# Causal depthwise convolution moved from VectorE/GpSimd taps to banded TensorE matmuls with DVE block transposes, with new window loads, a DRAM-built coefficient table and a three-slot x1 ring sharing memory with W_ih

A Trainium2 kernel in raw Bass, reviewed for correctness before it was run.

## The reference

~~~python
import numpy as np
import jax
import jax.numpy as jnp
def _softmax(x, axis=-1):
    return jax.nn.softmax(x, axis=axis)
def _gelu(x):
    return jax.nn.gelu(x, approximate=True)
def _silu(x):
    return jax.nn.silu(x)
def _sigmoid(x):
    return jax.nn.sigmoid(x)
def _layernorm(x, axis=-1, eps=1e-05):
    m = jnp.mean(x, axis=axis, keepdims=True)
    v = jnp.var(x, axis=axis, keepdims=True)
    return (x - m) / jnp.sqrt(v + eps)
def _scatter_add(tgt, idx, src, axis=0):
    return tgt.at[idx].add(src)
def _segment_sum(src, seg, n):
    return jax.ops.segment_sum(src, seg, n)
kernel_name = 'mk_cond_resid_d2_seqx_r4_ea204d'
def setup_inputs(seed: int=0):
    np.random.seed(seed)
    _w = jnp.asarray
    def _rec_inputs():
        import jax
        import jax.numpy as jnp
        _rk = jax.random.key(seed)
        x = -0.000125 + 0.9999 * jax.random.normal(jax.random.fold_in(_rk, 1), (16, 256, 512), jnp.float32)
        _lenS = 256 - jax.random.randint(jax.random.fold_in(_rk, 7), (16,), 0, max(1, 256 // 4) + 1, jnp.int32)
        _lenS2 = 256 - jax.random.randint(jax.random.fold_in(_rk, 8), (16,), 0, max(1, 256 // 4) + 1, jnp.int32)
        cond_2048 = 0.000782532 + 0.100527 * jax.random.normal(jax.random.fold_in(_rk, 11), (16, 512), jnp.float32)
        return (x, cond_2048)
    x, cond_2048 = _rec_inputs()
    def _L0_cond_setup():
        import jax, jax.numpy as jnp
        import numpy as np
        key = jax.random.key(seed)
        k1, k2 = jax.random.split(key)
        B, T, C, K = (4, 1024, 512, 4)
        x = jax.random.normal(k1, (B, T, C), dtype=jnp.float32)
        w = jax.random.normal(k2, (K, 1, C), dtype=jnp.float32) * 0.1
        return {'x': x, 'w': w}
    _L0_cond_all = _L0_cond_setup()
    _L0_cond_in = {k: v for k, v in _L0_cond_all.items() if k in ()}
    del _L0_cond_all
    def _L1_cond_setup():
        import jax, jax.numpy as jnp
        import numpy as np
        B, T, D = (16, 128, 512)
        key = jax.random.key(seed)
        k0, k1, k2, k3 = jax.random.split(key, 4)
        scale = 1.0 / np.sqrt(D)
        return {'initial_state': jax.random.normal(k0, (B, D), jnp.float32), 'inputs': jax.random.normal(k1, (B, T, D), jnp.float32), 'W_ih': jax.random.normal(k2, (D, 3 * D), jnp.float32) * scale, 'W_hh': jax.random.normal(k3, (D, 3 * D), jnp.float32) * scale, 'b_ih': jnp.zeros((3 * D,), jnp.float32), 'b_hh': jnp.zeros((3 * D,), jnp.float32)}
    _L1_cond_all = _L1_cond_setup()
    _L1_cond_in = {k: v for k, v in _L1_cond_all.items() if k in ('W_ih', 'W_hh', 'b_ih', 'b_hh')}
    del _L1_cond_all
    return {'x': x, 'cond_2048': cond_2048, 'L1_cond_W_ih': _L1_cond_in['W_ih'], 'L1_cond_W_hh': _L1_cond_in['W_hh'], 'L1_cond_b_ih': _L1_cond_in['b_ih'], 'L1_cond_b_hh': _L1_cond_in['b_hh']}
def reference(x, cond_2048, L1_cond_W_ih, L1_cond_W_hh, L1_cond_b_ih, L1_cond_b_hh):
    import jax
    import jax.numpy as jnp
    def _L0_cond_ref(x, w):
        import jax, jax.numpy as jnp
        import numpy as np
        K = w.shape[0]
        C = x.shape[-1]
        y = jax.lax.conv_general_dilated(x, w, window_strides=(1,), padding=[(K - 1, 0)], dimension_numbers=('NHC', 'HIO', 'NHC'), feature_group_count=C)
        return y
    def _L1_cond_ref(initial_state, inputs, W_ih, W_hh, b_ih, b_hh):
        import jax, jax.numpy as jnp
        import numpy as np
        B, T, D = (16, 128, 512)
        def cell(h, x):
            gi = x @ W_ih + b_ih
            gh = h @ W_hh + b_hh
            i_r, i_z, i_n = jnp.split(gi, 3, axis=-1)
            h_r, h_z, h_n = jnp.split(gh, 3, axis=-1)
            r = jax.nn.sigmoid(i_r + h_r)
            z = jax.nn.sigmoid(i_z + h_z)
            n = jnp.tanh(i_n + r * h_n)
            h_new = (1.0 - z) * n + z * h
            return (h_new, h_new)
        xs = jnp.swapaxes(inputs, 0, 1)
        _, hs = jax.lax.scan(cell, initial_state, xs)
        return jnp.swapaxes(hs, 0, 1)
    x = x + _L0_cond_ref(x, cond_2048[:, None, :])
    x = x + _L1_cond_ref(cond_2048, x, L1_cond_W_ih, L1_cond_W_hh, L1_cond_b_ih, L1_cond_b_hh)
    return x
_drawn_inputs = setup_inputs
def setup_inputs(seed=0):
    import zlib
    import numpy as np
    out = dict(_drawn_inputs(seed))
    spreads = {'L1_cond_b_ih': (0.0, 0.1), 'L1_cond_b_hh': (0.0, 0.1)}
    factors = {}
    for name, (base, spread) in spreads.items():
        noise = np.random.default_rng([zlib.crc32(name.encode()), seed]).standard_normal(out[name].shape)
        drawn = base * np.exp(spread * noise) if base else spread * noise
        out[name] = jnp.asarray(drawn.astype(out[name].dtype))
    for name, factor in factors.items():
        out[name] = (out[name] * factor).astype(out[name].dtype)
    return out
~~~

## The kernel before

This version passed the check below.

~~~python
import concourse.bass as bass
from concourse import mybir
from contextlib import ExitStack
F32 = mybir.dt.float32
F32R = mybir.dt.float32r
ALU = mybir.AluOpType
ACT = mybir.ActivationFunctionType
P = 128
J, C, D = 4, 4, 32
B, T, F = 16, 256, 512
K = 16
R, Z, N = 0, 1, 2
CB = C * B
H = 2
CH = C // H
HB = CH * B
BLOCKS = [8, 8] + [16] * 15
STARTS = [sum(BLOCKS[:k]) for k in range(len(BLOCKS))]
NB = len(BLOCKS)
TB = max(BLOCKS)
LAP = 128
WARM = 60
WHOLE = 2
FIRST = 2
HELPED = 3
PROD = 4
AHEAD = 5
RING = 4
def build(nc, x, cond, w_ih, w_hh, b_ih, b_hh, out):
    assert sum(BLOCKS) == T and J * D == P
    ctx = ExitStack()
    with ctx:
        def sb(name, shape, dt=F32):
            return ctx.enter_context(nc.sbuf_tensor(name, shape, dt))
        def pb(name):
            return ctx.enter_context(nc.psum_tensor(name, [P, 512], F32))
        def sem(name):
            return ctx.enter_context(nc.semaphore(name))
        xs = sb("xs", [P, C, (K - 1 + LAP) * B])
        x1 = sb("x1", [P, RING, C, TB * B])
        xhi, xlo = (sb(n, [P, 2, C, TB * B], F32R) for n in ("xhi", "xlo"))
        whi, wlo = (sb(n, [P, C, 3 * C * P], F32R) for n in ("whi", "wlo"))
        wih = sb("wih", [P, C, 3 * C * P])
        whh = sb("whh", [P, C, 3 * F])
        prod = sb("prod", [P, PROD, TB * B])
        cnd = sb("cnd", [P, C, B])
        bih = sb("bih", [P, 3 * C])
        bhh = sb("bhh", [P, 3 * C])
        bsum = sb("bsum", [P, 3 * C])
        bhn = sb("bhn", [P, C, B])
        gates = sb("gates", [P, 2, TB, 4 * CB])
        rz = sb("rz", [P, H, 2, HB, 2])
        an = sb("an", [P, H, HB, 2])
        zcp = sb("zcp", [P, H, HB, 2])
        nzh = sb("nzh", [P, H, HB, 2])
        hp = sb("hp", [P, 2, CB, 2])
        gt = sb("gt", [P, H, 3 * CH, D])
        arg = sb("arg", [P, H, 2 * HB])
        zeros = sb("zeros", [P, 512], mybir.dt.bfloat16)
        pg = [pb(f"pg{f}") for f in range(H)]
        pgi = [pb(f"pgi{i}") for i in range(2)]
        pwarm = pb("pwarm")
        s_wih = [sem(f"s_wih{c}") for c in range(C)]
        s_whh = sem("s_whh")
        s_small = sem("s_small")
        s_xl = [sem(f"s_xl{k}") for k in range(NB)]
        s_out = [sem(f"s_out{k}") for k in range(NB)]
        s_init = sem("s_init")
        s_bias = sem("s_bias")
        s_cv = sem("s_cv")
        s_pr = sem("s_pr")
        s_pa = sem("s_pa")
        s_xhi = sem("s_xhi")
        s_xlo = sem("s_xlo")
        s_whi = sem("s_whi")
        s_wlo = sem("s_wlo")
        s_gi = sem("s_gi")
        s_ev = sem("s_ev")
        def halves(name):
            return [sem(f"{name}{f}") for f in range(H)]
        s_gh = halves("s_gh")
        s_trz = halves("s_trz")
        s_tn = halves("s_tn")
        s_u = halves("s_u")
        s_hn = halves("s_hn")
        s_rz = halves("s_rz")
        s_zc = halves("s_zc")
        s_zh = halves("s_zh")
        s_an = halves("s_an")
        s_n = halves("s_n")
        s_h = halves("s_h")
        s_o = sem("s_o")
        block = ctx.enter_context(nc.Block())
        def h_of(t, f=None):
            return hp[:, (t + 1) % 2, slice(None) if f is None else slice(f * HB, (f + 1) * HB), 1]
        def gi(k, i, f):
            return gates[:, k % 2, i, f * 2 * HB:(f + 1) * 2 * HB]
        def gin(k, i, a, n):
            at = 2 * CB + 2 * a
            if isinstance(i, slice):
                return gates[:, k % 2, i, at:at + 2 * n].rearrange("p t (n s) -> p t n s", s=2)
            return gates[:, k % 2, i, at:at + 2 * n].rearrange("p (n s) -> p n s", s=2)
        def pairs(a):
            return a.rearrange("p n s -> p (n s)")
        step_of = [(k, t - STARTS[k]) for k in range(NB) for t in range(STARTS[k], STARTS[k] + BLOCKS[k])]
        def conv_ops(k):
            if k < HELPED:
                return [(tap, c) for tap in range(K) for c in range(C - 1)]
            return [(tap, c) for two in (0, 2) for tap in range(K) for c in (two, two + 1)]
        CONVOLVED = [sum(len(conv_ops(m)) for m in range(k + 1)) for k in range(NB)]
        NU = 3 * C
        def share(total, window, t):
            a, b = window
            return range(total * min(max(t - a, 0), b - a) // (b - a), total * min(max(t + 1 - a, 0), b - a) // (b - a))
        CONV = {2: (0, 7), 3: (7, 15)} | {k: (STARTS[k] - 2 * TB, STARTS[k] - TB - 2) for k in range(4, NB)}
        SPLIT = {2: (7, 7, 7, 7), 3: (11, 12, 15, 15)}
        SPLIT |= {k: tuple(STARTS[k] - TB + d for d in (-8, -7, -2, -1)) for k in range(4, NB)}
        PRODUCT = {1: (0, STARTS[1]), 2: (8, STARTS[2])} | {k: (STARTS[k] - TB, STARTS[k]) for k in range(3, NB)}
        def parts(k):
            return 1 if k < WHOLE else 3
        def units_done(k, t):
            per = C * parts(k)
            return [q // per for q in share(NU * per, PRODUCT[k], t) if q % per == per - 1]
        @block.sync
        def _(sp):
            def store(k):
                a, n = STARTS[k], BLOCKS[k]
                sp.wait_ge(s_o, a + n)
                sp.dma_start(out[:, :, a * B:(a + n) * B], x1[:, k % RING, :, 0:n * B]).then_inc(s_out[k], 16)
            sp.dma_start(cnd[:, :, :], cond).then_inc(s_small, 16)
            sp.dma_start(bih[:, :], b_ih).then_inc(s_small, 16)
            sp.dma_start(bhh[:, :], b_hh).then_inc(s_small, 16)
            for k in range(NB):
                a, n = STARTS[k], BLOCKS[k]
                if k == 2:
                    sp.wait_ge(s_whh, 16)
                if a >= LAP:
                    sp.wait_ge(s_cv, CONVOLVED[STARTS.index(a - LAP + n)])
                before = K - 1 if a == LAP else 0
                at = K - 1 + a % LAP
                sp.dma_start(xs[:, :, (at - before) * B:(at + n) * B],
                             x[:, :, (a - before) * B:(a + n) * B]).then_inc(s_xl[k], 16)
                if k >= AHEAD:
                    store(k - AHEAD)
            for k in range(NB - AHEAD, NB):
                store(k)
            for k in range(NB):
                sp.wait_ge(s_out[k], 16)
        @block.gpsimd
        def _(pool):
            pool.memset(zeros[:, :], 0.0).then_inc(s_init, 1)
            pool.memset(xs[:, :, 0:(K - 1) * B], 0.0).then_inc(s_init, 1)
            pool.memset(rz[:, :, :, :, :], 0.0).then_inc(s_init, 1)
            pool.memset(zcp[:, :, :, :], 0.0).then_inc(s_init, 1)
            def xlo_of(k, c):
                pool.wait_ge(s_xhi, C * (k - WHOLE) + c + 1)
                n = BLOCKS[k] * B
                pool.tensor_tensor(xlo[:, k % 2, c, 0:n], x1[:, k % RING, c, 0:n],
                                   xhi[:, k % 2, c, 0:n].bitcast(F32), ALU.subtract).then_inc(s_xlo, 1)
            def wlo_of(q):
                c, at = q // 2, slice(q % 2 * 3 * F // 2, (q % 2 + 1) * 3 * F // 2)
                pool.wait_ge(s_whi, c + 1)
                pool.tensor_tensor(wlo[:, c, at], wih[:, c, at], whi[:, c, at].bitcast(F32),
                                   ALU.subtract).then_inc(s_wlo, 1)
            def add_tap(k, tap):
                v, a, n = K * k + tap, STARTS[k], BLOCKS[k]
                o = x1[:, k % RING, C - 1, 0:n * B]
                pool.wait_ge(s_pr, v + 1)
                if tap:
                    pool.wait_ge(s_pa, v)
                else:
                    pool.wait_ge(s_xl[k], 16)
                pool.tensor_tensor(o, o if tap else xs[:, C - 1, (K - 1 + a) * B:(K - 1 + a + n) * B],
                                   prod[:, v % PROD, 0:n * B], ALU.add).then_inc(s_pa, 1)
            for tap in range(K):
                add_tap(0, tap)
            wlo_of(0)
            wlo_of(1)
            for tap in range(K):
                add_tap(1, tap)
            def add_out(t):
                k, i = step_of[t]
                for f in range(H):
                    pool.wait_ge(s_h[f], t + 2)
                o = x1[:, k % RING, :, i * B:(i + 1) * B]
                pool.tensor_tensor(o, o, h_of(t).rearrange("p (c b) -> p c b", c=C), ALU.add).then_inc(s_o, 1)
            for t in range(T):
                for f in range(H):
                    pool.wait_ge(s_rz[f], t + 1)
                    pool.wait_ge(s_h[f], t + 1)
                    pool.tensor_tensor(nzh[:, f, :, 1], rz[:, f, 1, :, 1], h_of(t - 1, f),
                                       ALU.mult).then_inc(s_zh[f], 1)
                    if f == 0 and t:
                        add_out(t - 1)
                if t < 2 * C - 2:
                    wlo_of(2 + t)
                for m in range(FIRST, HELPED):
                    for tap in share(K, CONV[m], t):
                        add_tap(m, tap)
                for m, steps in SPLIT.items():
                    for c in range(C):
                        if t == steps[c]:
                            xlo_of(m, c)
            add_out(T - 1)
        @block.tensor
        def _(pe):
            def product(k, q):
                n = BLOCKS[k] * B
                m = parts(k)
                u, c, part = q // (m * C), q // m % C, q % m
                v = NU * k + u
                if c == part == 0 and v >= 2:
                    pe.wait_ge(s_ev, v - 1)
                o = pgi[v % 2][:, 0:n]
                flags = {"start": c == part == 0, "stop": c == C - 1 and part == m - 1}
                if k < WHOLE:
                    if q == 0:
                        pe.wait_ge(s_cv, CONVOLVED[k])
                        pe.wait_ge(s_pa, K * (k + 1))
                    ins = pe.matmul(o, wih[:, c, u * P:(u + 1) * P], x1[:, k % RING, c, 0:n], **flags)
                else:
                    if q == 0:
                        pe.wait_ge(s_xlo, C * (k - WHOLE + 1))
                        pe.wait_ge(s_wlo, 2 * C)
                    w, xx = ((wlo, xhi), (whi, xlo), (whi, xhi))[part]
                    ins = pe.matmul(o, w[:, c, u * P:(u + 1) * P], xx[:, k % 2, c, 0:n], **flags)
                if flags["stop"]:
                    ins.then_inc(s_gi, 1)
            pe.wait_ge(s_init, 1)
            for _ in range(WARM):
                pe.matmul(pwarm[:, :], zeros[:, 0:P], zeros[:, :], start=True, stop=True)
            for c in range(C):
                pe.wait_ge(s_wih[c], 16)
            for q in range(NU * C):
                product(0, q)
            def recur(f, c):
                for j in range(J):
                    m = pe.matmul(pg[f][D * j:D * j + B, 0:3 * CH * D].rearrange("p (g n) -> p g n", g=3),
                                  hp[:, t % 2, B * c:B * (c + 1), 1],
                                  whh[:, c, :].rearrange("p (g j f n) -> p j f g n", g=3, j=J, f=H)[:, j, f],
                                  start=c == 0, stop=c == C - 1)
                return m
            pe.wait_ge(s_whh, 16)
            pe.wait_ge(s_bias, 10)
            for t in range(T):
                pe.wait_ge(s_h[0], t + 1)
                recur(0, 0)
                recur(0, 1)
                recur(1, 0)
                pe.wait_ge(s_h[1], t + 1)
                recur(0, 2)
                recur(0, 3).then_inc(s_gh[0], 1)
                recur(1, 1)
                recur(1, 2)
                recur(1, 3).then_inc(s_gh[1], 1)
                k, _ = step_of[t]
                if k + 1 < NB:
                    for q in share(NU * C * parts(k + 1), PRODUCT[k + 1], t):
                        product(k + 1, q)
        @block.scalar
        def _(act):
            act.wait_ge(s_xl[0], 16)
            for c in range(C):
                act.dma_start(wih[:, c, :], w_ih[:, c, :]).then_inc(s_wih[c], 16)
            act.dma_start(whh[:, :, :], w_hh).then_inc(s_whh, 16)
            def xhi_of(k, c):
                if k < HELPED and c == C - 1:
                    act.wait_ge(s_pa, K * (k + 1))
                else:
                    act.wait_ge(s_cv, CONVOLVED[k - 1] + conv_ops(k).index((K - 1, c)) + 1)
                if k >= WHOLE + 2:
                    act.wait_ge(s_gi, NU * (k - 1))
                n = BLOCKS[k] * B
                act.activation(xhi[:, k % 2, c, 0:n], x1[:, k % RING, c, 0:n], ACT.Copy).then_inc(s_xhi, 1)
            def whi_of(c):
                act.wait_ge(s_wih[c], 16)
                act.activation(whi[:, c, :], wih[:, c, :], ACT.Copy).then_inc(s_whi, 1)
            def tap_product(k, tap):
                v, a, n = K * k + tap, STARTS[k], BLOCKS[k]
                act.wait_ge(s_xl[k], 16)
                if v >= PROD:
                    act.wait_ge(s_pa, v - PROD + 1)
                act.activation(prod[:, v % PROD, 0:n * B], xs[:, C - 1, (a + tap) * B:(a + tap + n) * B], ACT.Copy,
                               scale=cnd[:, C - 1, tap:tap + 1]).then_inc(s_pr, 1)
            def copy(k, u):
                n = BLOCKS[k] * B
                v = NU * k + u
                g, c = divmod(u, C)
                act.wait_ge(s_gi, v + 1)
                if g == N:
                    o = gin(k, slice(0, BLOCKS[k]), c * B, B)[:, :, :, 1]
                else:
                    o = gi(k, slice(0, BLOCKS[k]), c // CH)[:, :, (g * CH + c % CH) * B:(g * CH + c % CH + 1) * B]
                act.activation(o, pgi[v % 2][:, 0:n].rearrange("p (t b) -> p t b", b=B), ACT.Identity,
                               bias=bsum[:, u:u + 1]).then_inc(s_ev, 1)
            act.wait_ge(s_small, 48)
            act.wait_ge(s_init, 4)
            for tap in range(K):
                tap_product(0, tap)
            whi_of(0)
            whi_of(1)
            act.wait_ge(s_bias, 10)
            for u in range(NU):
                for tap in range(K * u // NU, K * (u + 1) // NU):
                    tap_product(1, tap)
                copy(0, u)
            whi_of(2)
            whi_of(3)
            for t in range(T):
                k, i = step_of[t]
                for f in range(H):
                    act.wait_ge(s_u[f], t + 1)
                    act.activation(rz[:, f, :, :, 1], arg[:, f, :].rearrange("p (g n) -> p g n", g=2),
                                   ACT.Sigmoid).then_inc(s_rz[f], 1)
                    act.activation(zcp[:, f, :, 1], arg[:, f, HB:], ACT.Sigmoid, scale=-1.0).then_inc(s_zc[f], 1)
                    act.wait_ge(s_an[f], t + 1)
                    act.activation(nzh[:, f, :, 0], an[:, f, :, 1], ACT.Tanh).then_inc(s_n[f], 1)
                for m in range(FIRST, HELPED):
                    for tap in share(K, CONV[m], t):
                        tap_product(m, tap)
                for m, steps in SPLIT.items():
                    for c in range(C):
                        if t == steps[c]:
                            xhi_of(m, c)
                if k + 1 < NB:
                    for u in units_done(k + 1, t):
                        copy(k + 1, u)
        @block.vector
        def _(dve):
            def conv(k, q):
                a, n = STARTS[k] % LAP, BLOCKS[k]
                ops = conv_ops(k)
                tap, c = ops[q]
                if q == 0:
                    dve.wait_ge(s_xl[k], 16)
                    if k >= RING:
                        dve.wait_ge(s_out[k - RING], 16)
                if tap:
                    dve.wait_ge(s_cv, CONVOLVED[k] - len(ops) + ops.index((tap - 1, c)) + 1)
                o = x1[:, k % RING, c, 0:n * B]
                add = o if tap else xs[:, c, (K - 1 + a) * B:(K - 1 + a + n) * B]
                dve.scalar_tensor_tensor(o, xs[:, c, (a + tap) * B:(a + tap + n) * B], cnd[:, c, tap:tap + 1],
                                         add, ALU.mult, ALU.add).then_inc(s_cv, 1)
            def transpose_rz(f):
                n = 2 * CH * D
                dve.wait_ge(s_gh[f], t + 1)
                dve.transpose(gt[:, f, 0:2 * CH, :].rearrange("p c r -> p (c r)"),
                              pg[f][:, 0:n]).then_inc(s_trz[f], 1)
            def transpose_n(f):
                n = 2 * CH * D
                dve.transpose(gt[:, f, 2 * CH:, :].rearrange("p c r -> p (c r)"),
                              pg[f][:, n:n + CH * D]).then_inc(s_tn[f], 1)
            def args_rz(f):
                dve.wait_ge(s_trz[f], t + 1)
                dve.tensor_tensor(arg[:, f, :].rearrange("p (c b) -> p c b", b=B), gt[:, f, 0:2 * CH, 0:B],
                                  gi(k, i, f).rearrange("p (c b) -> p c b", b=B),
                                  ALU.add).then_inc(s_u[f], 1)
            def bias_n(f):
                dve.wait_ge(s_tn[f], t + 1)
                dve.tensor_tensor(gin(k, i, f * HB, HB)[:, :, 0].rearrange("p (c b) -> p c b", c=CH),
                                  gt[:, f, 2 * CH:, 0:B], bhn[:, f * CH:(f + 1) * CH, :],
                                  ALU.add).then_inc(s_hn[f], 1)
            def scan_n(f):
                dve.wait_ge(s_rz[f], t + 1)
                dve.wait_ge(s_hn[f], t + 1)
                dve.tensor_tensor_scan(pairs(an[:, f]), pairs(rz[:, f, 0]),
                                       pairs(gin(k, i, f * HB, HB)),
                                       0.0, ALU.mult, ALU.add).then_inc(s_an[f], 1)
            def scan_h(f):
                dve.wait_ge(s_n[f], t + 1)
                dve.wait_ge(s_zh[f], t + 1)
                dve.wait_ge(s_zc[f], t + 1)
                if t > 1:
                    dve.wait_ge(s_o, t - 1)
                dve.tensor_tensor_scan(pairs(hp[:, (t + 1) % 2, f * HB:(f + 1) * HB, :]),
                                       pairs(zcp[:, f]), pairs(nzh[:, f]),
                                       0.0, ALU.mult, ALU.add).then_inc(s_h[f], 1)
            for f in range(H):
                dve.memset(pg[f][:, :], 0.0).then_inc(s_bias, 1)
            dve.memset(an[:, :, :, :], 0.0).then_inc(s_bias, 1)
            dve.memset(bhn[:, :, :], 0.0).then_inc(s_bias, 1)
            dve.wait_ge(s_small, 48)
            dve.wait_ge(s_init, 4)
            for q in range(len(conv_ops(0))):
                conv(0, q)
            dve.tensor_tensor(bsum[:, 0:2 * C], bih[:, 0:2 * C], bhh[:, 0:2 * C], ALU.add).then_inc(s_bias, 1)
            dve.tensor_copy(bsum[:, 2 * C:], bih[:, 2 * C:]).then_inc(s_bias, 1)
            dve.wait_ge(s_bias, 4)
            for c in range(C):
                dve.tensor_scalar(bhn[:, c, :], bhn[:, c, :], bhh[:, 2 * C + c:2 * C + c + 1], None,
                                  ALU.add).then_inc(s_bias, 1)
            for f in range(H):
                dve.tensor_copy(h_of(-1, f).rearrange("p (c b) -> p c b", c=CH),
                                cnd[:, f * CH:(f + 1) * CH, :]).then_inc(s_h[f], 1)
            for q in range(len(conv_ops(1))):
                conv(1, q)
            for t in range(T):
                k, i = step_of[t]
                todo = [(m, q) for m in CONV for q in share(len(conv_ops(m)), CONV[m], t)]
                todo.reverse()
                def fill(n):
                    for _ in range(min(n, len(todo))):
                        conv(*todo.pop())
                if i == 0:
                    dve.wait_ge(s_ev, NU * (k + 1))
                transpose_rz(0)
                transpose_n(0)
                args_rz(0)
                bias_n(0)
                fill(1)
                scan_n(0)
                transpose_rz(1)
                transpose_n(1)
                args_rz(1)
                scan_h(0)
                bias_n(1)
                scan_n(1)
                fill(1)
                scan_h(1)
                fill(len(todo))
    return nc
def kernel(x, cond_2048, L1_cond_W_ih, L1_cond_W_hh, L1_cond_b_ih, L1_cond_b_hh):
    import numpy as np
    import concourse.bacc as bacc
    from concourse.bass_utils import run_bass_kernel_spmd
    def rows(a):
        return np.ascontiguousarray(np.asarray(a).reshape(J, C, D, -1).transpose(0, 2, 1, 3).reshape(P, C, -1))
    def bias(b):
        return np.ascontiguousarray(np.asarray(b).reshape(3, J, C, D).transpose(1, 3, 0, 2).reshape(P, 3 * C))
    w_ih = rows(L1_cond_W_ih).reshape(P, C, 3, J, C, D).transpose(0, 1, 2, 4, 3, 5).reshape(P, C, 3 * C, P)
    arrays = {
        "x": rows(np.asarray(x).transpose(2, 1, 0).reshape(F, T * B)),
        "cond": rows(np.asarray(cond_2048).T),
        "w_ih": np.ascontiguousarray(w_ih),
        "w_hh": rows(L1_cond_W_hh),
        "b_ih": bias(L1_cond_b_ih),
        "b_hh": bias(L1_cond_b_hh),
    }
    nc = bacc.Bacc("TRN2", target_bir_lowering=False, num_devices=1)
    args = [nc.dram_tensor(n, a.shape, F32, kind="ExternalInput").ap() for n, a in arrays.items()]
    out = nc.dram_tensor("out", (P, C, T * B), F32, kind="ExternalOutput").ap()
    build(nc, *args, out)
    r = run_bass_kernel_spmd(nc, [arrays], core_ids=[0])
    got = r.results[0]["out"].reshape(J, D, C, T, B).transpose(4, 3, 0, 2, 1)
    return np.ascontiguousarray(got.reshape(B, T, F))
~~~

## The change

The 16-tap depthwise convolution and its residual are taken off the Vector, Scalar and GpSimd engines and computed as small matmuls. Time windows of x go on the partitions in `xw`, and a banded coefficient table `tz` is built by writing padded taps to DRAM and reading them back with overlapping strides. Each group of matmuls fills `pcv`, and 32x32 DVE transposes return the result to channel-major form in `x1`. To fit SBUF, two of the three `x1` slots reuse the bytes of `wih` once its last readers are done, and the warm-up operand is borrowed from the zeroed `tz`.

~~~diff
--- before.py
+++ after.py
@@ -17,16 +17,15 @@
 BLOCKS = [8, 8] + [16] * 15
 STARTS = [sum(BLOCKS[:k]) for k in range(len(BLOCKS))]
 NB = len(BLOCKS)
 TB = max(BLOCKS)
-LAP = 128
 WARM = 60
 WHOLE = 2
-FIRST = 2
-HELPED = 3
-PROD = 4
-AHEAD = 5
-RING = 4
+PAIRS = 8
+W2 = 32
+QT = 4
+NT = CH * 4
+TAPS = 48
 def build(nc, x, cond, w_ih, w_hh, b_ih, b_hh, out):
     assert sum(BLOCKS) == T and J * D == P
     ctx = ExitStack()
     with ctx:
@@ -35,15 +34,16 @@
         def pb(name):
             return ctx.enter_context(nc.psum_tensor(name, [P, 512], F32))
         def sem(name):
             return ctx.enter_context(nc.semaphore(name))
-        xs = sb("xs", [P, C, (K - 1 + LAP) * B])
-        x1 = sb("x1", [P, RING, C, TB * B])
+        xw = [sb(f"xw{l}", [P, P // 2, 2, B]) for l in range(H)]
+        tz = sb("tz", [P, H, P // 2, 2 * CH * K])
+        cpad = sb("cpad", [P, C, TAPS])
+        xa = sb("xa", [P, 2, C, TB * B])
         xhi, xlo = (sb(n, [P, 2, C, TB * B], F32R) for n in ("xhi", "xlo"))
         whi, wlo = (sb(n, [P, C, 3 * C * P], F32R) for n in ("whi", "wlo"))
-        wih = sb("wih", [P, C, 3 * C * P])
+        over = sb("over", [P, C * 3 * C * P])
         whh = sb("whh", [P, C, 3 * F])
-        prod = sb("prod", [P, PROD, TB * B])
         cnd = sb("cnd", [P, C, B])
         bih = sb("bih", [P, 3 * C])
         bhh = sb("bhh", [P, 3 * C])
         bsum = sb("bsum", [P, 3 * C])
@@ -55,22 +55,30 @@
         nzh = sb("nzh", [P, H, HB, 2])
         hp = sb("hp", [P, 2, CB, 2])
         gt = sb("gt", [P, H, 3 * CH, D])
         arg = sb("arg", [P, H, 2 * HB])
-        zeros = sb("zeros", [P, 512], mybir.dt.bfloat16)
+        wih = over[:, :].rearrange("p (c n) -> p c n", c=C)
+        part = C * TB * B
+        x1 = [xa[:, :, :, :]] + [over[:, i * part:(i + 2) * part].rearrange("p (k c n) -> p k c n", k=2, c=C)
+                                 for i in (0, 2)]
+        scratch = nc.dram_tensor("taps", (P, C, TAPS), F32)
         pg = [pb(f"pg{f}") for f in range(H)]
         pgi = [pb(f"pgi{i}") for i in range(2)]
+        pcv = ctx.enter_context(nc.psum_tensor("pcv", [P, K * 2 * CH * K], F32))
         pwarm = pb("pwarm")
         s_wih = [sem(f"s_wih{c}") for c in range(C)]
         s_whh = sem("s_whh")
         s_small = sem("s_small")
-        s_xl = [sem(f"s_xl{k}") for k in range(NB)]
+        s_xw = [sem(f"s_xw{l}") for l in range(H)]
+        s_cp = sem("s_cp")
+        s_scr = sem("s_scr")
+        s_tz = sem("s_tz")
         s_out = [sem(f"s_out{k}") for k in range(NB)]
         s_init = sem("s_init")
+        s_warm = sem("s_warm")
         s_bias = sem("s_bias")
         s_cv = sem("s_cv")
-        s_pr = sem("s_pr")
-        s_pa = sem("s_pa")
+        s_x1 = sem("s_x1")
         s_xhi = sem("s_xhi")
         s_xlo = sem("s_xlo")
         s_whi = sem("s_whi")
         s_wlo = sem("s_wlo")
@@ -102,19 +110,22 @@
             return gates[:, k % 2, i, at:at + 2 * n].rearrange("p (n s) -> p n s", s=2)
         def pairs(a):
             return a.rearrange("p n s -> p (n s)")
         step_of = [(k, t - STARTS[k]) for k in range(NB) for t in range(STARTS[k], STARTS[k] + BLOCKS[k])]
-        def conv_ops(k):
-            if k < HELPED:
-                return [(tap, c) for tap in range(K) for c in range(C - 1)]
-            return [(tap, c) for two in (0, 2) for tap in range(K) for c in (two, two + 1)]
-        CONVOLVED = [sum(len(conv_ops(m)) for m in range(k + 1)) for k in range(NB)]
+        def x1_of(k, c):
+            n, at = STARTS[k] // TB, STARTS[k] % TB * B
+            return x1[n // 2 % 3][:, n % 2, c, at:at + BLOCKS[k] * B]
+        def convolved(k, c):
+            return NT * 2 * (STARTS[k] // (2 * TB)) + QT * (c + 1)
         NU = 3 * C
         def share(total, window, t):
             a, b = window
             return range(total * min(max(t - a, 0), b - a) // (b - a), total * min(max(t + 1 - a, 0), b - a) // (b - a))
-        CONV = {2: (0, 7), 3: (7, 15)} | {k: (STARTS[k] - 2 * TB, STARTS[k] - TB - 2) for k in range(4, NB)}
-        SPLIT = {2: (7, 7, 7, 7), 3: (11, 12, 15, 15)}
+        ROUNDS = {(1, 0): (2, 9), (1, 1): (11, 13), (2, 0): (15, 23), (2, 1): (27, 36)}
+        ROUNDS |= {(p, l): (32 * p - 56 + 16 * l, 32 * p - 44 + 16 * l) for p in range(3, PAIRS) for l in range(H)}
+        TURNED = {(1, 0): (9, 11), (1, 1): (13, 15), (2, 0): (23, 27), (2, 1): (36, 40)}
+        TURNED |= {(p, l): (32 * p - 44 + 16 * l, 32 * p - 40 + 16 * l) for p in range(3, PAIRS) for l in range(H)}
+        SPLIT = {2: (0, 1, 2, 3), 3: (11, 12, 15, 15)}
         SPLIT |= {k: tuple(STARTS[k] - TB + d for d in (-8, -7, -2, -1)) for k in range(4, NB)}
         PRODUCT = {1: (0, STARTS[1]), 2: (8, STARTS[2])} | {k: (STARTS[k] - TB, STARTS[k]) for k in range(3, NB)}
         def parts(k):
             return 1 if k < WHOLE else 3
@@ -125,65 +136,78 @@
         def _(sp):
             def store(k):
                 a, n = STARTS[k], BLOCKS[k]
                 sp.wait_ge(s_o, a + n)
-                sp.dma_start(out[:, :, a * B:(a + n) * B], x1[:, k % RING, :, 0:n * B]).then_inc(s_out[k], 16)
+                sp.dma_start(out[:, :, a * B:(a + n) * B], x1[a // TB // 2 % 3][:, a // TB % 2, :, a % TB * B:(a % TB + n) * B]).then_inc(s_out[k], 16)
+            def load(p, l):
+                if p:
+                    sp.wait_ge(s_cv, 2 * p - 1 + l)
+                else:
+                    sp.wait_ge(s_init, l + 1)
+                for i in range(2):
+                    t, w = 2 * TB * p + TB * (i - 1), TB if p == i == 0 else 0
+                    for g in range(2 * CH):
+                        c, e = l * CH + g // 2, g % 2
+                        sp.dma_start(xw[l][W2 * g + w:W2 * (g + 1), :, i, :],
+                                     x[:, c, (t + w) * B:(t + W2) * B].rearrange("(p e) (w b) -> e w p b", e=2, b=B)[e]
+                                     ).then_inc(s_xw[l], 16)
             sp.dma_start(cnd[:, :, :], cond).then_inc(s_small, 16)
+            load(0, 0)
+            load(0, 1)
             sp.dma_start(bih[:, :], b_ih).then_inc(s_small, 16)
             sp.dma_start(bhh[:, :], b_hh).then_inc(s_small, 16)
-            for k in range(NB):
-                a, n = STARTS[k], BLOCKS[k]
-                if k == 2:
-                    sp.wait_ge(s_whh, 16)
-                if a >= LAP:
-                    sp.wait_ge(s_cv, CONVOLVED[STARTS.index(a - LAP + n)])
-                before = K - 1 if a == LAP else 0
-                at = K - 1 + a % LAP
-                sp.dma_start(xs[:, :, (at - before) * B:(at + n) * B],
-                             x[:, :, (a - before) * B:(a + n) * B]).then_inc(s_xl[k], 16)
-                if k >= AHEAD:
-                    store(k - AHEAD)
-            for k in range(NB - AHEAD, NB):
+            for c in range(C):
+                sp.dma_start(wih[:, c, :], w_ih[:, c, :]).then_inc(s_wih[c], 16)
+            sp.dma_start(whh[:, :, :], w_hh).then_inc(s_whh, 16)
+            load(1, 0)
+            load(1, 1)
+            store(0)
+            load(2, 0)
+            load(2, 1)
+            store(1)
+            load(3, 0)
+            store(2)
+            load(3, 1)
+            for p in range(4, PAIRS):
+                for l in range(H):
+                    store(2 * p - 5 + l)
+                    load(p, l)
+            for k in range(2 * PAIRS - 5, NB):
                 store(k)
             for k in range(NB):
                 sp.wait_ge(s_out[k], 16)
         @block.gpsimd
         def _(pool):
-            pool.memset(zeros[:, :], 0.0).then_inc(s_init, 1)
-            pool.memset(xs[:, :, 0:(K - 1) * B], 0.0).then_inc(s_init, 1)
+            pool.memset(xw[0][:, :, 0, :], 0.0).then_inc(s_init, 1)
+            pool.memset(xw[1][:, :, 0, :], 0.0).then_inc(s_init, 1)
+            pool.memset(cpad[:, :, :], 0.0).then_inc(s_init, 1)
+            pool.wait_ge(s_init, 3)
+            pool.wait_ge(s_small, 16)
+            pool.tensor_copy(cpad[:, :, K:2 * K], cnd[:, :, :]).then_inc(s_cp, 1)
+            pool.wait_ge(s_cp, 1)
+            pool.tensor_scalar(cpad[:, :, 2 * K - 1:2 * K], cpad[:, :, 2 * K - 1:2 * K], 1.0, None,
+                               ALU.add).then_inc(s_cp, 1)
+            pool.memset(tz[:, 1, :, :], 0.0).then_inc(s_init, 1)
             pool.memset(rz[:, :, :, :, :], 0.0).then_inc(s_init, 1)
             pool.memset(zcp[:, :, :, :], 0.0).then_inc(s_init, 1)
             def xlo_of(k, c):
                 pool.wait_ge(s_xhi, C * (k - WHOLE) + c + 1)
                 n = BLOCKS[k] * B
-                pool.tensor_tensor(xlo[:, k % 2, c, 0:n], x1[:, k % RING, c, 0:n],
+                pool.tensor_tensor(xlo[:, k % 2, c, 0:n], x1_of(k, c),
                                    xhi[:, k % 2, c, 0:n].bitcast(F32), ALU.subtract).then_inc(s_xlo, 1)
             def wlo_of(q):
                 c, at = q // 2, slice(q % 2 * 3 * F // 2, (q % 2 + 1) * 3 * F // 2)
                 pool.wait_ge(s_whi, c + 1)
                 pool.tensor_tensor(wlo[:, c, at], wih[:, c, at], whi[:, c, at].bitcast(F32),
                                    ALU.subtract).then_inc(s_wlo, 1)
-            def add_tap(k, tap):
-                v, a, n = K * k + tap, STARTS[k], BLOCKS[k]
-                o = x1[:, k % RING, C - 1, 0:n * B]
-                pool.wait_ge(s_pr, v + 1)
-                if tap:
-                    pool.wait_ge(s_pa, v)
-                else:
-                    pool.wait_ge(s_xl[k], 16)
-                pool.tensor_tensor(o, o if tap else xs[:, C - 1, (K - 1 + a) * B:(K - 1 + a + n) * B],
-                                   prod[:, v % PROD, 0:n * B], ALU.add).then_inc(s_pa, 1)
-            for tap in range(K):
-                add_tap(0, tap)
-            wlo_of(0)
-            wlo_of(1)
-            for tap in range(K):
-                add_tap(1, tap)
+            for q in range(2 * C):
+                wlo_of(q)
             def add_out(t):
                 k, i = step_of[t]
                 for f in range(H):
                     pool.wait_ge(s_h[f], t + 2)
-                o = x1[:, k % RING, :, i * B:(i + 1) * B]
+                n, at = t // TB, t % TB * B
+                o = x1[n // 2 % 3][:, n % 2, :, at:at + B]
                 pool.tensor_tensor(o, o, h_of(t).rearrange("p (c b) -> p c b", c=C), ALU.add).then_inc(s_o, 1)
             for t in range(T):
                 for f in range(H):
                     pool.wait_ge(s_rz[f], t + 1)
@@ -191,13 +215,8 @@
                     pool.tensor_tensor(nzh[:, f, :, 1], rz[:, f, 1, :, 1], h_of(t - 1, f),
                                        ALU.mult).then_inc(s_zh[f], 1)
                     if f == 0 and t:
                         add_out(t - 1)
-                if t < 2 * C - 2:
-                    wlo_of(2 + t)
-                for m in range(FIRST, HELPED):
-                    for tap in share(K, CONV[m], t):
-                        add_tap(m, tap)
                 for m, steps in SPLIT.items():
                     for c in range(C):
                         if t == steps[c]:
                             xlo_of(m, c)
@@ -214,22 +233,38 @@
                 o = pgi[v % 2][:, 0:n]
                 flags = {"start": c == part == 0, "stop": c == C - 1 and part == m - 1}
                 if k < WHOLE:
                     if q == 0:
-                        pe.wait_ge(s_cv, CONVOLVED[k])
-                        pe.wait_ge(s_pa, K * (k + 1))
-                    ins = pe.matmul(o, wih[:, c, u * P:(u + 1) * P], x1[:, k % RING, c, 0:n], **flags)
+                        pe.wait_ge(s_x1, convolved(k, C - 1))
+                    ins = pe.matmul(o, wih[:, c, u * P:(u + 1) * P], x1_of(k, c), **flags)
                 else:
                     if q == 0:
                         pe.wait_ge(s_xlo, C * (k - WHOLE + 1))
                         pe.wait_ge(s_wlo, 2 * C)
                     w, xx = ((wlo, xhi), (whi, xlo), (whi, xhi))[part]
                     ins = pe.matmul(o, w[:, c, u * P:(u + 1) * P], xx[:, k % 2, c, 0:n], **flags)
                 if flags["stop"]:
                     ins.then_inc(s_gi, 1)
-            pe.wait_ge(s_init, 1)
+            def turn(p, l, r):
+                if r == 0:
+                    pe.wait_ge(s_xw[l], 128 * (p + 1))
+                    if p == l == 0:
+                        pe.wait_ge(s_tz, 128)
+                    else:
+                        pe.wait_ge(s_x1, NT * (2 * p + l))
+                for j in range(J):
+                    m = pe.matmul(pcv[D * j:D * (j + 1), r * 2 * CH * K:(r + 1) * 2 * CH * K],
+                                  xw[l][:, j * K + r, :, :].rearrange("p i b -> p (i b)"),
+                                  tz[:, l, j * K + r, :], start=True, stop=True)
+                if r == K - 1:
+                    m.then_inc(s_cv, 1)
+            pe.wait_ge(s_bias, 1)
+            zeros = tz[:, 0, 0:4, :].rearrange("p d n -> p (d n)").bitcast(mybir.dt.bfloat16)
             for _ in range(WARM):
-                pe.matmul(pwarm[:, :], zeros[:, 0:P], zeros[:, :], start=True, stop=True)
+                pe.matmul(pwarm[:, :], zeros[:, 0:P], zeros, start=True, stop=True).then_inc(s_warm, 1)
+            for l in range(H):
+                for r in range(K):
+                    turn(0, l, r)
             for c in range(C):
                 pe.wait_ge(s_wih[c], 16)
             for q in range(NU * C):
                 product(0, q)
@@ -240,9 +275,9 @@
                                   whh[:, c, :].rearrange("p (g j f n) -> p j f g n", g=3, j=J, f=H)[:, j, f],
                                   start=c == 0, stop=c == C - 1)
                 return m
             pe.wait_ge(s_whh, 16)
-            pe.wait_ge(s_bias, 10)
+            pe.wait_ge(s_bias, 11)
             for t in range(T):
                 pe.wait_ge(s_h[0], t + 1)
                 recur(0, 0)
                 recur(0, 1)
@@ -256,33 +291,34 @@
                 k, _ = step_of[t]
                 if k + 1 < NB:
                     for q in share(NU * C * parts(k + 1), PRODUCT[k + 1], t):
                         product(k + 1, q)
+                for (p, l), window in ROUNDS.items():
+                    for r in share(K, window, t):
+                        turn(p, l, r)
         @block.scalar
         def _(act):
-            act.wait_ge(s_xl[0], 16)
-            for c in range(C):
-                act.dma_start(wih[:, c, :], w_ih[:, c, :]).then_inc(s_wih[c], 16)
-            act.dma_start(whh[:, :, :], w_hh).then_inc(s_whh, 16)
+            act.wait_ge(s_cp, 2)
+            act.dma_start(scratch[:, :, :], cpad[:, :, :]).then_inc(s_scr, 16)
+            act.wait_ge(s_scr, 16)
+            act.wait_ge(s_bias, 1)
+            act.wait_ge(s_init, 4)
+            act.wait_ge(s_warm, WARM)
+            for l in range(H):
+                for g in range(2 * CH):
+                    c, e = l * CH + g // 2, g % 2
+                    act.dma_start(tz[W2 * g:W2 * (g + 1), l, :, g * K:(g + 1) * K],
+                                  bass.AP(scratch, (e * C + c) * TAPS, [[1, W2], [2 * C * TAPS, P // 2], [1, K]])
+                                  ).then_inc(s_tz, 16)
             def xhi_of(k, c):
-                if k < HELPED and c == C - 1:
-                    act.wait_ge(s_pa, K * (k + 1))
-                else:
-                    act.wait_ge(s_cv, CONVOLVED[k - 1] + conv_ops(k).index((K - 1, c)) + 1)
-                if k >= WHOLE + 2:
+                act.wait_ge(s_x1, convolved(k, c))
+                if k > WHOLE + 1:
                     act.wait_ge(s_gi, NU * (k - 1))
                 n = BLOCKS[k] * B
-                act.activation(xhi[:, k % 2, c, 0:n], x1[:, k % RING, c, 0:n], ACT.Copy).then_inc(s_xhi, 1)
+                act.activation(xhi[:, k % 2, c, 0:n], x1_of(k, c), ACT.Copy).then_inc(s_xhi, 1)
             def whi_of(c):
                 act.wait_ge(s_wih[c], 16)
                 act.activation(whi[:, c, :], wih[:, c, :], ACT.Copy).then_inc(s_whi, 1)
-            def tap_product(k, tap):
-                v, a, n = K * k + tap, STARTS[k], BLOCKS[k]
-                act.wait_ge(s_xl[k], 16)
-                if v >= PROD:
-                    act.wait_ge(s_pa, v - PROD + 1)
-                act.activation(prod[:, v % PROD, 0:n * B], xs[:, C - 1, (a + tap) * B:(a + tap + n) * B], ACT.Copy,
-                               scale=cnd[:, C - 1, tap:tap + 1]).then_inc(s_pr, 1)
             def copy(k, u):
                 n = BLOCKS[k] * B
                 v = NU * k + u
                 g, c = divmod(u, C)
@@ -292,21 +328,14 @@
                 else:
                     o = gi(k, slice(0, BLOCKS[k]), c // CH)[:, :, (g * CH + c % CH) * B:(g * CH + c % CH + 1) * B]
                 act.activation(o, pgi[v % 2][:, 0:n].rearrange("p (t b) -> p t b", b=B), ACT.Identity,
                                bias=bsum[:, u:u + 1]).then_inc(s_ev, 1)
-            act.wait_ge(s_small, 48)
-            act.wait_ge(s_init, 4)
-            for tap in range(K):
-                tap_product(0, tap)
-            whi_of(0)
-            whi_of(1)
-            act.wait_ge(s_bias, 10)
+            for c in range(C):
+                whi_of(c)
+            act.wait_ge(s_bias, 11)
+            act.wait_ge(s_init, 6)
             for u in range(NU):
-                for tap in range(K * u // NU, K * (u + 1) // NU):
-                    tap_product(1, tap)
                 copy(0, u)
-            whi_of(2)
-            whi_of(3)
             for t in range(T):
                 k, i = step_of[t]
                 for f in range(H):
                     act.wait_ge(s_u[f], t + 1)
@@ -314,11 +343,8 @@
                                    ACT.Sigmoid).then_inc(s_rz[f], 1)
                     act.activation(zcp[:, f, :, 1], arg[:, f, HB:], ACT.Sigmoid, scale=-1.0).then_inc(s_zc[f], 1)
                     act.wait_ge(s_an[f], t + 1)
                     act.activation(nzh[:, f, :, 0], an[:, f, :, 1], ACT.Tanh).then_inc(s_n[f], 1)
-                for m in range(FIRST, HELPED):
-                    for tap in share(K, CONV[m], t):
-                        tap_product(m, tap)
                 for m, steps in SPLIT.items():
                     for c in range(C):
                         if t == steps[c]:
                             xhi_of(m, c)
@@ -326,22 +352,23 @@
                     for u in units_done(k + 1, t):
                         copy(k + 1, u)
         @block.vector
         def _(dve):
-            def conv(k, q):
-                a, n = STARTS[k] % LAP, BLOCKS[k]
-                ops = conv_ops(k)
-                tap, c = ops[q]
+            def spread(p, l, q):
+                c, a = l * CH + q // QT, q % QT * QT
                 if q == 0:
-                    dve.wait_ge(s_xl[k], 16)
-                    if k >= RING:
-                        dve.wait_ge(s_out[k - RING], 16)
-                if tap:
-                    dve.wait_ge(s_cv, CONVOLVED[k] - len(ops) + ops.index((tap - 1, c)) + 1)
-                o = x1[:, k % RING, c, 0:n * B]
-                add = o if tap else xs[:, c, (K - 1 + a) * B:(K - 1 + a + n) * B]
-                dve.scalar_tensor_tensor(o, xs[:, c, (a + tap) * B:(a + tap + n) * B], cnd[:, c, tap:tap + 1],
-                                         add, ALU.mult, ALU.add).then_inc(s_cv, 1)
+                    dve.wait_ge(s_cv, 2 * p + l + 1)
+                    if p == 1 and l == 0:
+                        dve.wait_ge(s_gi, 2 * NU)
+                        dve.wait_ge(s_wlo, 2 * C)
+                    if p > 2:
+                        dve.wait_ge(s_out[2 * p - 5], 16)
+                        dve.wait_ge(s_out[2 * p - 4], 16)
+                cols = pcv[:, :].rearrange("p (d x s) -> p s d x", d=K, s=K)
+                lo, hi = K - 1 - a, K - 1 - a - QT
+                cols = cols[:, lo:(hi if hi >= 0 else None):-1, :, 2 * (q // QT):2 * (q // QT) + 2]
+                o = x1[p % 3][:, :, c, a * B:(a + QT) * B].rearrange("p i (t b) -> p t i b", b=B)
+                dve.transpose(o, cols).then_inc(s_x1, 1)
             def transpose_rz(f):
                 n = 2 * CH * D
                 dve.wait_ge(s_gh[f], t + 1)
                 dve.transpose(gt[:, f, 0:2 * CH, :].rearrange("p c r -> p (c r)"),
@@ -374,34 +401,34 @@
                     dve.wait_ge(s_o, t - 1)
                 dve.tensor_tensor_scan(pairs(hp[:, (t + 1) % 2, f * HB:(f + 1) * HB, :]),
                                        pairs(zcp[:, f]), pairs(nzh[:, f]),
                                        0.0, ALU.mult, ALU.add).then_inc(s_h[f], 1)
+            dve.memset(tz[:, 0, :, :], 0.0).then_inc(s_bias, 1)
             for f in range(H):
                 dve.memset(pg[f][:, :], 0.0).then_inc(s_bias, 1)
             dve.memset(an[:, :, :, :], 0.0).then_inc(s_bias, 1)
             dve.memset(bhn[:, :, :], 0.0).then_inc(s_bias, 1)
             dve.wait_ge(s_small, 48)
-            dve.wait_ge(s_init, 4)
-            for q in range(len(conv_ops(0))):
-                conv(0, q)
+            dve.wait_ge(s_init, 6)
             dve.tensor_tensor(bsum[:, 0:2 * C], bih[:, 0:2 * C], bhh[:, 0:2 * C], ALU.add).then_inc(s_bias, 1)
             dve.tensor_copy(bsum[:, 2 * C:], bih[:, 2 * C:]).then_inc(s_bias, 1)
-            dve.wait_ge(s_bias, 4)
+            dve.wait_ge(s_bias, 5)
             for c in range(C):
                 dve.tensor_scalar(bhn[:, c, :], bhn[:, c, :], bhh[:, 2 * C + c:2 * C + c + 1], None,
                                   ALU.add).then_inc(s_bias, 1)
             for f in range(H):
                 dve.tensor_copy(h_of(-1, f).rearrange("p (c b) -> p c b", c=CH),
                                 cnd[:, f * CH:(f + 1) * CH, :]).then_inc(s_h[f], 1)
-            for q in range(len(conv_ops(1))):
-                conv(1, q)
+            for l in range(H):
+                for q in range(NT):
+                    spread(0, l, q)
             for t in range(T):
                 k, i = step_of[t]
-                todo = [(m, q) for m in CONV for q in share(len(conv_ops(m)), CONV[m], t)]
+                todo = [(p, l, q) for (p, l), window in TURNED.items() for q in share(NT, window, t)]
                 todo.reverse()
                 def fill(n):
                     for _ in range(min(n, len(todo))):
-                        conv(*todo.pop())
+                        spread(*todo.pop())
                 if i == 0:
                     dve.wait_ge(s_ev, NU * (k + 1))
                 transpose_rz(0)
                 transpose_n(0)
~~~

## The check

The check is the build for the chip, then a run in the instruction-level simulator with its race detector on. The run must end, and the outputs must be finite and agree with the reference within bounds. The ways it can end:

A. it passes
B. a data race: two accesses to the same memory (SBUF, PSUM or DRAM) that nothing orders, a PSUM bank conflict among them
C. a semaphore race: a wait that different increments can meet, or an increment or clear that is not ordered with a wait and can change what the wait sees
D. deadlock or hang: instructions wait on each other for ever, whether the build finds the cycle, the simulator stops, or the run times out
E. NaN or inf turns up in an output or on the way
F. wrong values: finite, but they differ from the reference by more than the check allows
G. a read of memory that was never written or still holds another tile's data, or an access out of bounds
H. the build refuses the kernel: no space, an operand or instruction that the hardware rules do not allow, or a check of the builder such as low-precision accumulation
I. the chip stops the program with an error

## The review, before the run

**Band algebra: safe.** `tz` at (w, s) reads `cpad[w + s]`, and the taps sit at 16..31. `spread` picks s = 15 - a, so tap = w - a - 1. Output a sits at window position 16 + a, which gives the causal taps, and the `+1.0` at index 31 is the residual. The largest DRAM index is 336 + 31 + 24192 + 15 = 24574, below 24576. The unused head of window 0 is zeroed and the off-diagonal blocks of `tz` are memset.

**Layout: safe if the builder takes it.** The matmul output partition is 32j + 16i + b and the column is 64r + 16g + s. The transpose reads (d, e) as 32 columns, so it lands on channel 32j + 2r + e. `cols[:, lo:hi:-1, ...]` needs negative slicing, and the transpose operands have shapes [P,4,16,2] and [P,4,2,16]. Both are new to this kernel, as is the size-changing `bitcast` for `zeros`.

**Space: safe.** Named SBUF tensors total 211,856 bytes per partition, the same as the passing version. PSUM uses 7 of 8 banks, and no 64-column output crosses a bank.

**PSUM: safe.** Repeated `start=True` in one bank clears written bits, not data (the Trainium skill, "PSUM — Partial Sum Buffer"). `turn` waits `s_x1 >= 8*(2p+l)` before overwriting `pcv`, and `spread` waits `s_cv >= 2p+l+1`.

**Window loads: safe.** Eight DMAs add 128 to `s_xw[l]`. `load(p,l)` waits for `turn(p-1,l)`, which itself waited for 128*p, so rounds never mix. `s_tz` is waited at its full 128.

**`over` reuse: safe.** `spread(1,0,0)` waits `s_gi >= 24` and `s_wlo >= 8`. The latter covers ACT's reads through `s_whi`.

**Deadlock: none found.** Each `TURNED` window starts where its `ROUNDS` window ends. SP's order is satisfiable: for example `load(2,0)` needs `s_o >= 8` and `s_cv >= 3`, both met before PE reaches t = 15. `spread(7,0)` at t = 180 needs `store(10)`, which needs `s_o >= 160`. The `s_bias` waits of 1, 5 and 11 and the `s_init` waits of 3, 4 and 6 match their counts.

**`s_small`: not closed.** SP issues `cnd`, then the window loads, then `b_ih` and `b_hh`, all three adding 16 to `s_small`. The old code only waited for 48. The new `pool.wait_ge(s_small, 16)` stands before `pool.tensor_copy(cpad[:, :, K:2 * K], cnd[:, :, :])`.

SP does not wait for `cnd` before issuing the bias DMAs; it passes only `s_init` 1 and 2. Nothing orders the bias increments after Pool's wait. Sixteen can come from `b_ih` alone, or from parts of several DMAs. The Trainium skill, "DMA: Bandwidth & Descriptors", says DMAs of one issuing engine do not complete in order, and that DMAs in flight together need separate semaphores. Simulated timing probably lands `cnd` first, but that is not an ordering.

**`s_out[0]`: not closed.** Slot 0 holds times 0..31, which are blocks 0, 1 and 2 because the first two blocks have length 8. At p = 3, `spread` waits `s_out[2 * p - 5]` and `s_out[2 * p - 4]`, that is 1 and 2. The read by `store(0)` of `x1[0]` is never waited on before DVE overwrites it at t = 52. Pool's `add_out` writes are ordered through `s_o`, but the DMA's read is not. This comes much later in the run than the `s_small` wait.

Both gaps close only if the detector treats one queue's DMAs as completing in order. The old code's separate `s_xl`, `s_out` and `s_wih` semaphores suggest that it does not.

**Numerics: safe.** The convolution stays fp32, and folding 1 into a tap costs one rounding.

Least trust: `pool.wait_ge(s_small, 16)`.

Chances: A 22%, B 16%, C 49%, D 2%, E 1%, F 2%, G 1%, H 6%, I 1%.

Forecast: C

## The result

The version failed with a semaphore race.

~~~text
SemaphoreRace: SP (I-71) increments semaphore 105:s_small from 16 to 32 and is not ordered after Pool (I-262)'s wait for it >= 16, which can be met by SP (I-52) (incremented it to 16) and also by this update: on hardware the wait may pass after either.
~~~

## The repair

A later version passed the same check. Against the failing version:

~~~diff
--- before.py
+++ after.py
@@ -73,6 +73,7 @@
         s_scr = sem("s_scr")
         s_tz = sem("s_tz")
         s_out = [sem(f"s_out{k}") for k in range(NB)]
+        s_cnd = sem("s_cnd")
         s_init = sem("s_init")
         s_warm = sem("s_warm")
         s_bias = sem("s_bias")
@@ -150,7 +151,7 @@
                         sp.dma_start(xw[l][W2 * g + w:W2 * (g + 1), :, i, :],
                                      x[:, c, (t + w) * B:(t + W2) * B].rearrange("(p e) (w b) -> e w p b", e=2, b=B)[e]
                                      ).then_inc(s_xw[l], 16)
-            sp.dma_start(cnd[:, :, :], cond).then_inc(s_small, 16)
+            sp.dma_start(cnd[:, :, :], cond).then_inc(s_cnd, 16)
             load(0, 0)
             load(0, 1)
             sp.dma_start(bih[:, :], b_ih).then_inc(s_small, 16)
@@ -181,7 +182,7 @@
             pool.memset(xw[1][:, :, 0, :], 0.0).then_inc(s_init, 1)
             pool.memset(cpad[:, :, :], 0.0).then_inc(s_init, 1)
             pool.wait_ge(s_init, 3)
-            pool.wait_ge(s_small, 16)
+            pool.wait_ge(s_cnd, 16)
             pool.tensor_copy(cpad[:, :, K:2 * K], cnd[:, :, :]).then_inc(s_cp, 1)
             pool.wait_ge(s_cp, 1)
             pool.tensor_scalar(cpad[:, :, 2 * K - 1:2 * K], cpad[:, :, 2 * K - 1:2 * K], 1.0, None,
@@ -407,7 +408,8 @@
                 dve.memset(pg[f][:, :], 0.0).then_inc(s_bias, 1)
             dve.memset(an[:, :, :, :], 0.0).then_inc(s_bias, 1)
             dve.memset(bhn[:, :, :], 0.0).then_inc(s_bias, 1)
-            dve.wait_ge(s_small, 48)
+            dve.wait_ge(s_cnd, 16)
+            dve.wait_ge(s_small, 32)
             dve.wait_ge(s_init, 6)
             dve.tensor_tensor(bsum[:, 0:2 * C], bih[:, 0:2 * C], bhh[:, 0:2 * C], ALU.add).then_inc(s_bias, 1)
             dve.tensor_copy(bsum[:, 2 * C:], bih[:, 2 * C:]).then_inc(s_bias, 1)
~~~

## Which parts matter

Each of these was run through the same check:

- only the part of the repair at lines 76 to 76 (from `s_init = sem("s_init")`) of the failing version: failed with a semaphore race, as before
- the repair without its part at lines 153 to 153 (from `sp.dma_start(cnd[:, :, :], cond).then_inc(s_small, 16)`) of the failing version: deadlocked ("DeadlockException: Deadlock detected! / simulate(): machine quiescent with 52 timeline(s) still parked — deadlock: /   core 0 I-15030: parked on SemWait { wait: SyncWait { sync_type: semaphore, id: 108, ant_name: Some("s_cp"), wait_mode: sem_ge_imm, wait_value: Some(2), wait_reg: None }, receive_overhead_ns: 4 }")
- the repair without its part at lines 184 to 184 (from `pool.wait_ge(s_small, 16)`) of the failing version: failed with a semaphore race ("SemaphoreRace: Pool (I-262) waits for semaphore $105 s_small >= 16, which can be met by SP (I-71) (incremented it to 16) and also by SP (I-72) (incremented it to 32): on hardware the wait may pass after either.")
- the repair without its part at lines 410 to 410 (from `dve.wait_ge(s_small, 48)`) of the failing version: deadlocked ("DeadlockException: Deadlock detected! / simulate(): machine quiescent with 40 timeline(s) still parked — deadlock: /   core 0 I-15053: parked on SemWait { wait: SyncWait { sync_type: semaphore, id: 131, ant_name: Some("s_bias"), wait_mode: sem_ge_imm, wait_value: Some(11), wait_reg: None }, receive_overhead_ns: 4 }")

## Why

**The fault.** Three DMAs count on one semaphore, and one wait asks for only part of the count. SP issues these in order:

`sp.dma_start(cnd[:, :, :], cond).then_inc(s_small, 16)`
`load(0, 0)` and `load(0, 1)`
`sp.dma_start(bih[:, :], b_ih).then_inc(s_small, 16)`
`sp.dma_start(bhh[:, :], b_hh).then_inc(s_small, 16)`

The total is 48. In the version before, both readers of `s_small` waited for 48, which only all three DMAs together can meet. The change moved the first use of `cnd` to Pool and added `pool.wait_ge(s_small, 16)`. Any 16 of the 48 increments meet that wait.

**How the message comes about.** Each `load(0, l)` is one wait and eight DMAs, so two loads take 18 instructions. If a wait takes one number, I-52 plus 18 puts the loads at I-53 to I-70, so I-52 is the `cnd` load and I-71 the `b_ih` load. One of the part runs agrees: with `cnd` moved off, it names I-71 and I-72 as the increments of `s_small` to 16 and 32.

In the failing run I-52 brought the count to 16 and I-71 to 32. I-71 would be safe if it were ordered after Pool's wait. Before it, SP waits only in `sp.wait_ge(s_init, l + 1)`, for 1 and 2. Those counts come from Pool memsets that stand before Pool's wait in Pool's own code. Nothing Pool does after the wait holds SP back before I-71.

**The repair.** It gives `cnd` its own `s_cnd`. Pool waits for 16 out of 16 on it. DVE waits for all of `s_cnd` and all 32 of `s_small`. Every remaining wait on either semaphore asks for its full total, so this cures the fault and does not merely quiet the check.

The declaration of `s_cnd` alone changes nothing: that run failed as before. The other three parts must go together:

- Without the moved increment, Pool's new wait stands before the `tensor_copy` and `tensor_scalar` that raise `s_cp`. `s_cnd` then has no producer, Pool stops there, and ACT's `act.wait_ge(s_cp, 2)` is the parked wait printed.
- Without Pool's new wait, Pool still asks for 16 of `s_small`, which now belongs to the two bias loads. The same class of race returns. Pool would also be reading `cnd` on the strength of a bias load.
- Without the DVE part, `dve.wait_ge(s_small, 48)` asks for more than the 32 that exist. DVE has raised `s_bias` five times before that line, and the other six increments come after it. The parked wait for 11 is ACT's, because PE must first pass a wait on `s_x1` that DVE has not raised.

**Not settled.** The DVE part was removed only as a whole. Its `dve.wait_ge(s_cnd, 16)` may be redundant, since `dve.wait_ge(s_init, 6)` needs Pool memsets that follow Pool's own wait on `s_cnd` (not run). Keeping the shared semaphore and making Pool wait for 48 would also ask for the full count, at the price of a later start (not run).

## On a chip

Harm is possible. By the Trainium skill, "DMA: Bandwidth & Descriptors", each engine adds its own share to the semaphore, so fast engines' increments for `b_ih` and `b_hh` can fill the 16 while a slower engine's part of `cnd` has not landed; Pool would then copy stale taps for some partitions. The sixteen window loads between them make this unlikely in time but do not order it; no chip run is shown.

## The review in hindsight

The review was right. The deciding step was to ask who may increment after the wait, not which DMA lands first: "Nothing orders the bias increments after Pool's wait." It also noted that SP passes only the two `s_init` waits before the bias loads; these lead back to earlier Pool memsets.

Its second suspicion has a flaw. It said of `store(0)` that "the DMA's read is not" ordered, and gave B 16%. The repaired version passed with that code untouched.

The skill page it cited also says that within one queue of one engine, when a later descriptor completes, an earlier one has finished reading. `store(0)` and `store(1)` both come from SP, and both sides lead with 128 partitions, so each uses all 16 engines. The wait on `s_out[1]` therefore covers `store(0)`'s read on a chip. How the detector models this is not shown.

The sentence "Both gaps close only if the detector treats one queue's DMAs as completing in order" lumped the two together. One is a shared count; the other is a read followed by a write, which needs a weaker guarantee.

## What to carry to other kernels

When a change adds an earlier consumer of one of several loads that share a semaphore, compare the new wait with the total of all increments. For a wait on less than the total, check that no other load's increments can help to meet it, for instance because each of them is ordered after the wait; issue order on one DMA queue is not that ordering. Give the load its own semaphore, and then correct every other wait on both counts: the part runs show that a leftover total deadlocks and a leftover partial wait races again.
